# A change to a kernel

A Trainium2 kernel in raw Bass. Each change is traced through the code before it is run; then its result is given, and at the end why.

## The inputs

From the reference program:

~~~python
kernel_name = 'mk_conv_seq_d2_conv_nchw192_9d1003'
~~~

The reference program's inputs, by name, type and shape:

~~~text
x: float32 [4, 192, 128, 128]
L0_conv_g1: float32 [192]
L0_conv_b1: float32 [192]
L0_conv_w_qkv: float32 [576, 192, 1, 1]
L0_conv_w_dw: float32 [576, 1, 3, 3]
L0_conv_temp: float32 [6, 1, 1]
L0_conv_w_head: float32 [6, 6, 3, 3]
L0_conv_w_proj: float32 [192, 192, 1, 1]
L0_conv_g2: float32 [192]
L0_conv_b2: float32 [192]
L0_conv_w_fc1: float32 [384, 192]
L0_conv_b_fc1: float32 [384]
L0_conv_w_fc2: float32 [192, 384]
L0_conv_b_fc2: float32 [192]
L0_conv_w_sa: float32 [1, 192, 3, 3]
L0_conv_b_sa: float32 [1]
L1_conv_ln_w: float32 [192]
L1_conv_ln_b: float32 [192]
L1_conv_in_proj_w: float32 [384, 192]
L1_conv_conv_w: float32 [192, 1, 3, 3]
L1_conv_conv_b: float32 [192]
L1_conv_x_proj_w: float32 [4, 20, 192]
L1_conv_dt_proj_w: float32 [4, 192, 12]
L1_conv_dt_proj_b: float32 [4, 192]
L1_conv_A_log: float32 [4, 192, 4]
L1_conv_Ds: float32 [4, 192]
L1_conv_out_norm_w: float32 [192]
L1_conv_out_norm_b: float32 [192]
L1_conv_out_proj_w: float32 [192, 192]
~~~

## The kernel

This version passes the check below. Parts that the changes do not touch are left out, as marked.

~~~python
import concourse.bass as bass
from concourse import mybir
from contextlib import ExitStack
import numpy as np
FP32 = mybir.dt.float32
BF16 = mybir.dt.bfloat16
ALU = mybir.AluOpType
ACT = mybir.ActivationFunctionType
AXX = mybir.AxisListType.X
B, C, HH, WW = 4, 192, 128, 128
L = HH * WW
P = 96
# ... lines 13 to 50 left out
def attention_statistics(nc, d):
    with ExitStack() as ctx:
# ... lines 53 to 62 left out
        PRODS = 6
        mean_w = sb("mean_w", [P, P])
        ones = sb("ones", [P, P])
        ident = sb("ident", [P, P])
# ... lines 67 to 148 left out
        loads = [(ident, d["ident"][0:P, 0:P]), (ln_gb, d["ln1_gb"]), (wqkv, d["wqkv"]), (wdw, d["wdw"]),
# ... lines 150 to 209 left out
        def _(pool):
# ... lines 211 to 221 left out
            def clear(rows):
                z = zeros[:, None, None, :].to_broadcast(rows.shape)
                nc.gpsimd.tensor_tensor(rows, z, z, ALU.add).then_inc(zeros_ready, 1)
            def sum_x(k):
                pool.wait_ge(x_loaded[k.p], (k.pairs + 1) * DMA)
                pool.wait_ge(mu_ready, k.q)
                nc.gpsimd.tensor_tensor(x_sum[:], x_in[k.p][:, 0], x_in[k.p][:, 1], ALU.add).then_inc(x_summed, 1)
            def sum_squares(k):
                pool.wait_ge(sq_ready, k.q + 1)
                pool.wait_ge(var_ready, k.q)
                nc.gpsimd.tensor_tensor(sq_sum[:], sq[:, 0], sq[:, 1], ALU.add).then_inc(sq_summed, 1)
# ... lines 233 to 236 left out
            def add(k, half, t):
                out = vc[k.p][:, 1] if half else qc[:]
                n = half * 9 + t
                if t == 1:
# ... lines 241 to 245 left out
                    first = prod[(n - 1) % PRODS][:]
                else:
                    pool.wait_ge(prod_ready, k.c * PTAPS + n + 1)
                    pool.wait_ge(add_seq, k.c * PSUMS + half * 8 + t - 1)
                    first = out
                nc.gpsimd.tensor_tensor(out, first, prod[n % PRODS][:], ALU.add).then_inc(add_seq, 1)
            def step(k):
# ... lines 253 to 259 left out
                if k.back(3).is_convolved:
                    add(k.back(3), 0, 1)
                if k.back(1).is_real:
                    sum_squares(k.back(1))
                if k.back(3).is_convolved:
                    for t in range(2, 9):
                        add(k.back(3), 0, t)
                    for t in range(1, 9):
                        add(k.back(3), 1, t)
            image_loop(pool, step, LATE, start)
        @block.vector
        def _(dve):
            dve.wait_ge(w_loaded, DMA * len(loads))
            for t in range(9):
                nc.vector.tensor_scalar(qdiag[:, t, :], ident[:], wdw[:, 0, t:t + 1], None, ALU.mult)
            for dx in range(3):
                nc.vector.tensor_tensor(head_w[:, :, 3 * dx:3 * dx + 3, :], head_w[:, :, 3 * dx:3 * dx + 3, :],
                                        head_mask[:], ALU.mult).then_inc(v_prep, 1)
            dve.wait_ge(v_prep, 3)
            hw = head_w[:].rearrange("p h (x y) c -> p h x y c", x=3)
            for h in range(2):
                nc.vector.tensor_tensor(head_conv[:, h], hw[:, h, :, 0, :], hw[:, h, :, 1, :], ALU.add).then_inc(v_prep, 1)
            dve.wait_ge(v_prep, 5)
            for h in range(2):
                last = nc.vector.tensor_tensor(head_conv[:, h], head_conv[:, h], hw[:, h, :, 2, :], ALU.add)
            last.then_inc(w_ready, 1)
            dve.wait_ge(w_ready, 2)
            def conv(k, tiles, op0):
                done = k.c * VTAPS + op0
                for t, (dy, dx) in enumerate(TAPS):
                    for h, (src, out) in enumerate(tiles):
                        window = raw[k.p][:, src, dy:dy + ROWS, dx:dx + WW]
                        w = wdw[:, src, t:t + 1]
                        if t == 0:
                            ins = nc.vector.tensor_scalar(out, window, w, None, ALU.mult)
                        else:
                            dve.wait_ge(conv_seq, done + len(tiles) * (t - 1) + h + 1)
                            ins = nc.vector.scalar_tensor_tensor(out, window, w, out, ALU.mult, ALU.add)
                        ins.then_inc(conv_seq, 1)
# ... lines 299 to 310 left out
            def normalize(k):
# ... lines 312 to 314 left out
                nc.vector.tensor_tensor(xc[k.p][:], xc[k.p][:], r, ALU.mult).then_inc(xr_done, 1)
# ... lines 316 to 319 left out
                for h in range(2):
                    last = nc.vector.tensor_scalar(x1[k.p][:, h], xc[k.p][:, h], ln_gb[:, h, 0:1], ln_gb[:, h, 1:2],
                                                   ALU.mult, ALU.add)
# ... lines 323 to 333 left out
            def end(b):
                n = [0]
                def link(ins):
                    n[0] += 1
                    ins.then_inc(fin_v, 1)
# ... lines 339 to 342 left out
                eye = ident[:].unsqueeze(1).broadcast_to([P, 2, P])
                nc.vector.tensor_tensor(dk[:], gram_ps[:, :, 2 * P:3 * P], eye, ALU.mult).then_inc(fin_v, 1)
                n[0] = 1
                dq_done = link(nc.vector.tensor_tensor(dq[:], gram_ps[:, :, 0:P], eye, ALU.mult))
# ... lines 347 to 364 left out
                for h in range(2):
                    last = nc.vector.tensor_scalar(gs[:, h], gs[:, h], nqs[:, h:h + 1], temp[:, h:h + 1],
                                                   ALU.mult, ALU.mult)
                k = link(last)
                after(k)
                k = link(nc.vector.tensor_tensor(s_pad[:, :, 1:HD + 1], gs[:], nks[:], ALU.mult))
# ... lines 371 to 373 left out
                link(nc.vector.tensor_scalar(mx[:], mx[:], -1.0, None, ALU.mult))
# ... lines 375 to 377 left out
                for h in range(2):
                    for j in range(3):
                        r = slice(32 * j, 32 * j + 32)
                        last = nc.vector.tensor_scalar(attn_bd[r, h, r], ex[r, h], sm[r, h:h + 1], None, ALU.mult)
# ... lines 382 to 388 left out
        def _(act):
# ... lines 390 to 400 left out
            def rows_above(k):
# ... lines 402 to 408 left out
                nc.scalar.copy(raw[k.p][:, :, 0:2, 1:WW + 1],
# ... lines 410 to 414 left out
            def take_qkv(k, tiles):
                for t in tiles:
                    act.wait_ge(qkv_ready, k.q * 6 + t + 1)
                    nc.scalar.copy(raw[k.p][:, t, 2:ROWS + 2, 1:WW + 1],
# ... lines 419 to 422 left out
            def take_q(k, i):
                act.wait_ge(gram_done, k.c)
                act.wait_ge(qt_ready, k.c * 2 + i + 1)
                nc.scalar.copy(qkt[:, 2 * i:2 * i + 2, :, 0, :], qt_ps[i][:]).then_inc(qt_evac, 1)
            def take_k(k, i):
                act.wait_ge(kt_ready, k.c * 2 + i + 1)
                nc.scalar.copy(qkt[:, 2 * i:2 * i + 2, :, 1, :], kt_ps[:]).then_inc(kt_evac, 1)
            def product(k, n):
# ... lines 431 to 433 left out
                added = lambda m: m // 9 * 8 + max(m % 9, 1)
                if n >= PRODS:
                    act.wait_ge(add_seq, k.c * PSUMS + added(n - PRODS))
                elif k.is_first:
                    act.wait_ge(add_seq, k.c * PSUMS)
                else:
                    act.wait_ge(add_seq, k.c * PSUMS - PSUMS + added(n + 18 - PRODS))
# ... lines 441 to 494 left out
        def _(pe):
            pe.wait_ge(w_ready, 2)
            pe.wait_ge(w_loaded, DMA * len(loads))
            def q_conv(k, i):
# ... lines 499 to 505 left out
                for r in range(2):
                    last = nc.tensor.transpose(qt_ps[i][:, r, 1], qc[:, 2 * i + r], ident[:])
                last.then_inc(qt_ready, 1)
            def k_transpose(k, i):
                pe.wait_ge(conv_seq, k.c * VTAPS + 18)
                pe.wait_ge(kt_evac, k.c * 2 + i)
                for r in range(2):
                    for h in range(2):
                        last = nc.tensor.transpose(kt_ps[:, r, h], kc[:, h, 2 * i + r], ident[:])
# ... lines 515 to 574 left out
def attention_and_mlp(nc, d):
    with ExitStack() as ctx:
# ... lines 577 to 611 left out
        y_ps = [ps(f"y_ps{p}", [P, NPX]) for p in range(2)]
# ... lines 613 to 668 left out
        def _(sp):
# ... lines 670 to 691 left out
            def place(b, s, first):
                if isinstance(s, int) and s < 0:
                    return None if first else (b - 1, s + CHUNKS)
# ... lines 695 to 697 left out
            def step(b, s, p, first, last):
                store_x2(b, s, p)
                if not (last and isinstance(s, int) and s + 2 >= CHUNKS):
                    load(*place(b, s + 2, first), p)
                at = place(b, s - 3, first)
                if at:
                    store_taps(*at, 1 - p)
                at = place(b, s - 2, first)
                if at:
                    store_y(*at, p)
            def image(b, first=False, last=False):
                sp.wait_ge(o_ready, b * CHUNKS)
                sp.dma_start(mt[:], d["mt"][b]).then_inc(mt_loaded, DMA)
                for s in range(4):
                    step(b, s, s % 2, first, last)
                with sp.Fori(2, CHUNKS // 2 - 1) as j:
                    for p in range(2):
                        step(b, j * 2 + p, p, first, last)
                for s in (CHUNKS - 2, CHUNKS - 1):
                    step(b, s, s % 2, first, last)
            for p in range(2):
                load(0, p, p, waits=False)
            image(0, first=True)
# ... lines 721 to 733 left out
        def _(pool):
# ... lines 735 to 738 left out
            def sum_squares(k):
                pool.wait_ge(sq_ready, k.q + 1)
                pool.wait_ge(var_ready, k.q)
                nc.gpsimd.tensor_tensor(sq_sum[:], sq[:, 0], sq[:, 1], ALU.add).then_inc(sq_summed, 1)
            def sum_x2(k):
                pool.wait_ge(x2_ready, k.q + 1)
                pool.wait_ge(mu_ready, k.q)
                nc.gpsimd.tensor_tensor(x2_sum[:], x2[k.p][:, 0], x2[k.p][:, 1], ALU.add).then_inc(x2_summed, 1)
# ... lines 747 to 753 left out
        def _(dve):
# ... lines 755 to 761 left out
            def add_x1(k):
# ... lines 763 to 766 left out
                nc.vector.tensor_tensor(x2[k.p][:], x1[k.p][:], o_ps[:], ALU.add).then_inc(x2_ready, 1)
            def normalize(k):
# ... lines 769 to 771 left out
                nc.vector.tensor_tensor(xn[k.p][:], xn[k.p][:], r, ALU.mult).then_inc(xr_done, 1)
# ... lines 773 to 775 left out
                for h in range(2):
                    last = nc.vector.tensor_scalar(xg[k.p][:, h], xn[k.p][:, h], ln_gb[:, h, 0:1], ln_gb[:, h, 1:2],
                                                   ALU.mult, ALU.add)
# ... lines 779 to 794 left out
        def _(act):
# ... lines 796 to 812 left out
            def gelu_y(k):
# ... lines 814 to 816 left out
                for h in range(2):
                    act.wait_ge(y_ready, k.q * 2 + h + 1)
                    nc.scalar.activation(y[k.p][:, h], y_ps[h][:], ACT.Gelu, bias=b2[:, h:h + 1]).then_inc(y_gelu, 1)
# ... lines 820 to 833 left out
        def _(pe):
# ... lines 835 to 860 left out
            def fc2(k, h):
                pe.wait_ge(h_gelu, k.q * 3 + 3)
                pe.wait_ge(y_gelu, k.q * 2)
                for t in range(3):
                    last = nc.tensor.matmul(y_ps[h][:], w2[:, t, P * h:P * h + P], hid[:, t], start=(t == 0), stop=(t == 2))
# ... lines 866 to 890 left out
DIRS, RANK, STATES = 4, 12, 4
NDT, NBC = DIRS * RANK, DIRS * 2 * STATES
def gate_and_scan_inputs(nc, d):
    with ExitStack() as ctx:
# ... lines 895 to 1039 left out
        def _(pool):
# ... lines 1041 to 1049 left out
            def clear(rows):
                z = zeros[:, None, None, :].to_broadcast(rows.shape)
                nc.gpsimd.tensor_tensor(rows, z, z, ALU.add).then_inc(zeros_ready, 1)
            def add_last_tap(k):
                pool.wait_ge(prod_ready, k.c + 1)
                pool.wait_ge(conv_seq, k.c * VTAPS + VTAPS)
                nc.gpsimd.tensor_tensor(acc[k.p][:], acc[k.p][:], prod[k.p][:], ALU.add).then_inc(tail_added, 1)
            def sum_squares(k):
                pool.wait_ge(sq_ready, k.q + 1)
                pool.wait_ge(var_ready, k.q)
                nc.gpsimd.tensor_tensor(sq_sum[:], sq[:, 0], sq[:, 1], ALU.add).then_inc(sq_summed, 1)
            def times_gate(k):
# ... lines 1062 to 1064 left out
                nc.gpsimd.tensor_tensor(y[k.p][:], y[k.p][:], g, ALU.mult).then_inc(gated, 1)
            def add_gated(k):
                pool.wait_ge(x4_stored[k.p], k.pairs * DMA)
                pool.wait_ge(gated, k.q + 1)
                nc.gpsimd.tensor_tensor(x4[k.p][:], x2[k.p][:], y[k.p][:], ALU.add).then_inc(x4_ready, 1)
                pool.wait_ge(x4_ready, k.q + 1)
                pool.wait_ge(mu_ready, k.q)
                nc.gpsimd.tensor_tensor(x4_sum[:], x4[k.p][:, 0], x4[k.p][:, 1], ALU.add).then_inc(x4_summed, 1)
# ... lines 1073 to 1092 left out
        def _(dve):
# ... lines 1094 to 1097 left out
            for h in range(2):
                last = nc.vector.tensor_scalar(w_in[:, h], w_in[:, h], ln_gb[:, h, 0:1], None, ALU.mult)
            last.then_inc(w_folded, 1)
            def conv(k, lo, hi):
# ... lines 1102 to 1104 left out
                for i in range(lo, hi):
# ... lines 1106 to 1108 left out
                    if t == 0:
                        ins = nc.vector.tensor_scalar(acc[k.p][:, h], window, w, None, ALU.mult)
                    else:
                        dve.wait_ge(conv_seq, k.c * VTAPS + i - 1)
                        ins = nc.vector.scalar_tensor_tensor(acc[k.p][:, h], window, w, acc[k.p][:, h], ALU.mult, ALU.add)
                    ins.then_inc(conv_seq, 1)
# ... lines 1115 to 1120 left out
            def normalize(k):
# ... lines 1122 to 1128 left out
                nc.vector.tensor_tensor(xg[k.p][:], xn[k.p][:], r, ALU.mult).then_inc(xg_ready, 1)
# ... lines 1130 to 1141 left out
        def _(act):
# ... lines 1143 to 1161 left out
            def rows_above(k):
# ... lines 1163 to 1168 left out
                nc.scalar.copy(raw[k.p][:, :, 0:2, 1:WW + 1],
# ... lines 1170 to 1202 left out
            def take_xd(k):
                act.wait_ge(xd_ready, k.c + 1)
                act.wait_ge(u_stored[k.p], k.c_pairs * U_DMAS * DMA)
                nc.scalar.copy(xd[k.p][:], xd_ps[0:NDT + NBC, :]).then_inc(xd_evac, 1)
# ... lines 1207 to 1288 left out
def split_and_turn(nc, d):
    with ExitStack() as ctx:
# ... lines 1291 to 1326 left out
        def _(sp):
            for g in range(2):
                for e in range(2):
                    at = 64 * g + 32 * e
                    sp.dma_start(rows[at:at + 32, :], by_order[g, e]).then_inc(loaded, DMA)
            for e in range(2):
                at = B * RANK * e
                sp.dma_start(dts[at:at + B * RANK, :], dt_order[e]).then_inc(dt_loaded, DMA)
            def step(n, p, j):
# ... lines 1336 to 1339 left out
                for g in range(2):
                    for e in range(2):
                        at = 64 * g + 32 * e
                        for k in range(3):
                            dst = d["bcs"][2 * e + g].rearrange("q (k r) n -> k q r n", k=3)[k]
                            sp.dma_start(dst[:, :, px], parts[p][at:at + 32, k, :]).then_inc(stored[p], DMA)
                sp.wait_ge(turned[p], j + 1)
                for e in range(2):
                    at = B * RANK * e
                    sp.dma_start(dt_order[e][:, px], dtt[p][at:at + B * RANK, :]).then_inc(dt_stored[p], DMA)
# ... lines 1350 to 1362 left out
        def _(act):
            act.wait_ge(loaded, 4 * DMA)
            def step(n, p, j):
                act.wait_ge(rested[p], j)
                nc.scalar.copy(flat[p][0:64, :], rows[0:64, bass.ds(n * SPLIT, SPLIT)]).then_inc(by_row[p], 1)
                act.wait_ge(rested[p], j + 1)
                act.wait_ge(stored[p], j * STORES * DMA)
                nc.scalar.copy(parts[p][:, 1, :], rest[p][:]).then_inc(middle[p], 1)
# ... lines 1371 to 1381 left out
                nc.vector.tensor_copy(parts[p][:, 0, :], flat[p][:]).then_inc(high[p], 1)
                dve.wait_ge(high[p], j + 1)
                dve.wait_ge(low[p], j)
                dve.wait_ge(middle[p], j)
                nc.vector.tensor_tensor(rest[p][:], flat[p][:], parts[p][:, 0, :], ALU.subtract).then_inc(rested[p], 1)
                dve.wait_ge(middle[p], j + 1)
                dve.wait_ge(rested[p], j + 1)
                nc.vector.tensor_tensor(parts[p][:, 2, :], rest[p][:], parts[p][:, 1, :], ALU.subtract).then_inc(low[p], 1)
            steps(dve, step)
UNIT = 512
UNITS = L // UNIT
GROUPS = UNITS // 4
TILES = B * C // 128
ORDER = [(0, False, False), (1, True, False), (3, True, True), (2, False, True)]
EXP_CAP = 2.0 ** 63
LOG_MAX = 88.72283
TINY = 2.0 ** -22
RATE_MAX = 2.0 ** 120
DT_MIN = 2.0 ** -113
def selective_scans(nc, d):
    with ExitStack() as ctx:
        def sb(name, shape, dt=FP32):
            return ctx.enter_context(nc.sbuf_tensor("d_" + name, shape, dt))
        def ps(name, shape):
            return ctx.enter_context(nc.psum_tensor("d_" + name, shape, FP32))
        sems = []
        ctx.callback(nc.all_engine_barrier)
        ctx.callback(nc.clear_and_free_semaphores, sems)
        def sem(name):
            sems.append(nc.alloc_semaphore("d_" + name))
            return sems[-1]
        def two(name):
            return [sem(f"{name}{p}") for p in range(2)]
        u = sb("u", [128, L])
        y = sb("y", [128, L])
        ident = sb("ident", [128, 128])
        sel = sb("sel", [6 * 2 * STATES, 2 * STATES, 128], BF16)
        w_dt = sb("w_dt", [2 * RANK, DIRS, 128])
        dt_bias = sb("dt_bias", [128, DIRS])
        a_log = sb("a_log", [128, DIRS * STATES])
        a = sb("a", [128, DIRS * STATES])
        skip = sb("skip", [128, DIRS])
        skip_sum = sb("skip_sum", [128, 1])
        zero = sb("zero", [128, 2])
        dts = [sb(f"dts{h}", [2 * RANK, 2 * UNIT]) for h in range(2)]
        bcs = [sb(f"bcs{h}", [6 * 2 * STATES, 2 * UNIT], BF16) for h in range(2)]
        ex = [sb(f"ex{p}", [128, UNIT]) for p in range(2)]
        dt = [sb(f"dt{p}", [128, UNIT]) for p in range(2)]
        du = [sb(f"du{p}", [128, UNIT]) for p in range(2)]
        da = [sb(f"da{p}", [128, STATES, UNIT]) for p in range(2)]
        h = [sb(f"h{p}", [128, STATES, UNIT]) for p in range(2)]
        hc = [sb(f"hc{p}", [128, STATES, UNIT]) for p in range(2)]
        sel32 = hc[0][0:6 * 2 * STATES, 0:2].rearrange("p a (b c) -> p (a b) c", c=128)
        raw_ps = ps("raw_ps", [128, UNIT])
        b_ps = [ps(f"b_ps{n}", [128, UNIT]) for n in range(STATES)]
        c_ps = [ps(f"c_ps{p}", [128, UNIT]) for p in range(2)]
        y_ps = ps("y_ps", [128, UNIT])
        const_ready = sem("const_ready")
        ident_loaded = sem("ident_loaded")
        w_loaded = sem("w_loaded")
        u_begun = sem("u_begun")
        u_loaded = sem("u_loaded")
        a_capped = sem("a_capped")
        sel_ready = sem("sel_ready")
        a_exp = sem("a_exp")
        a_ready = sem("a_ready")
        y_stored = sem("y_stored")
        xd_loaded = two("xd_loaded")
        raw_ready = two("raw_ready")
        e_ready = two("e_ready")
        clipped = two("clipped")
        ln_ready = two("ln_ready")
        dt_max = two("dt_max")
        dt_ready = two("dt_ready")
        du_ready = two("du_ready")
        da_ready = two("da_ready")
        b_ready = two("b_ready")
        dbu_ready = two("dbu_ready")
        scanned = two("scanned")
        c_ready = two("c_ready")
# ... lines 1462 to 1467 stand in the diff
        yv = d["ys"].rearrange("b c n -> (b c) n")
        class Unit:
            def __init__(self, t, o, j, i):
                self.t, self.o, self.j, self.i, self.p = t, o, j, i, i % 2
                self.first = isinstance(j, int) and j == 0 and i == 0
                self.direction, self.columns, self.reverse = ORDER[o]
                self.n = (t * len(ORDER) + o) * HALF + j * 2 + i // 2
                self.k = j * -4 + (UNITS - 1 - i) if self.reverse else j * 4 + i
                self.groups = (t * len(ORDER) + o) * GROUPS + j
                self.very_first = self.first and o == 0
            def following(self):
                if self.i < 3:
                    return Unit(self.t, self.o, self.j, self.i + 1)
                if isinstance(self.j, int) and self.j == GROUPS - 1:
                    return Unit(self.t, self.o + 1, 0, 0) if self.o + 1 < len(ORDER) else None
                return Unit(self.t, self.o, self.j + 1, 0)
            def loaded(self, x):
                at = (1 - self.p if self.reverse else self.p) * UNIT
                return x[self.i // 2][:, at:at + UNIT]
            def states(self, k):
                return self.n * STATES + k
            def before(self, k):
                if self.very_first:
                    return self.n * STATES
                return self.n * STATES + (k if self.p else k - STATES)
            def where(self, x):
# ... lines 1494 to 1499 stand in the diff
                return x[:, ::-1] if self.reverse else x
        def units(eng, body, start, end):
            with eng.Fori(0, PAIRS) as pair:
                with eng.Fori(0, TILES // PAIRS) as third:
                    t = pair * (TILES // PAIRS) + third
                    start(t, pair, third)
                    last = None
                    for o in range(len(ORDER)):
                        def group(j, before, after):
                            own = [before, *(Unit(t, o, j, i) for i in range(4)), after]
                            for i in range(4):
                                body(*own[i:i + 3])
                            return own[4]
                        group(0, last, Unit(t, o, 1, 0))
                        with eng.Fori(1, GROUPS - 1) as j:
                            group(j, Unit(t, o, j - 1, 3), Unit(t, o, j + 1, 0))
                        last = group(GROUPS - 1, Unit(t, o, GROUPS - 2, 3),
                                     Unit(t, o + 1, 0, 0) if o + 1 < len(ORDER) else None)
                    end(t, last)
        block = ctx.enter_context(nc.Block())
        @block.sync
        def _(sp):
            sp.dma_start(ident[:], d["ident"]).then_inc(ident_loaded, DMA)
# ... lines 1523 to 1530 stand in the diff
                    sp.dma_start(skip[:], d["skip"][third]).then_inc(w_loaded, DMA)
                    sp.dma_start(sel32, d["sel"][third]).then_inc(w_loaded, DMA)
# ... lines 1533 to 1539 stand in the diff
                        k = x.k if x.reverse else j * 4 + 2 * half
                        px = bass.ds(k * UNIT, 2 * UNIT)
                        if not (o == 0 and isinstance(j, int) and j == 0):
                            sp.wait_ge(c_ready[1], x.states(0) - STATES)
                        src = d["dts"][x.direction, bass.ds(pair * 2, 2), :, px]
                        sp.dma_start(dts[half][:], src.rearrange("i r n -> (i r) n")).then_inc(xd_loaded[half], DMA)
                        sp.dma_start(bcs[half][:], d["bcs"][x.direction, pair, :, px]).then_inc(xd_loaded[half], DMA)
                    for o in range(len(ORDER)):
                        stores = o == len(ORDER) - 1
                        for half in range(2):
                            load(o, 0, half)
                        if o == 0:
                            for at in range(U_CUT, L, U_CUT):
                                sp.dma_start(u[:, at:at + U_CUT],
                                             uv[bass.ds(t * 128, 128), at:at + U_CUT]).then_inc(u_loaded, DMA)
                        with sp.Fori(1, GROUPS) as j:
                            for half in range(2):
                                load(o, j, half)
                                if stores:
                                    store(Unit(t, o, j - 1, 2 * half))
                                    store(Unit(t, o, j - 1, 2 * half + 1))
                        if stores:
                            for i in range(4):
                                store(Unit(t, o, GROUPS - 1, i))
            sp.wait_ge(y_stored, TILES * UNITS * DMA)
        @block.gpsimd
        def _(pool):
            nc.gpsimd.memset(zero[:, 0:1], 0.0)
            nc.gpsimd.memset(zero[:, 1:2], 1.0).then_inc(const_ready, 1)
            def start(t, pair, third):
                pool.wait_ge(u_begun, (t + 1) * DMA)
                times_u(Unit(t, 0, 0, 0))
            def times_u(x):
                pool.wait_ge(dt_ready[x.p], x.n + 1)
                pool.wait_ge(dbu_ready[x.p], x.states(0))
                nc.gpsimd.tensor_tensor(x.shaped(du[x.p][:]), x.shaped(dt[x.p][:]), x.where(u),
                                        ALU.mult).then_inc(du_ready[x.p], 1)
            def times_c(x, n):
                pool.wait_ge(scanned[x.p], x.states(n + 1))
                pool.wait_ge(cs_ready[x.p], x.states(n + 1))
                nc.gpsimd.tensor_tensor(hc[x.p][:, n], h[x.p][:, n], hc[x.p][:, n], ALU.mult).then_inc(hc_ready[x.p], 1)
            def body(before, x, after):
                times_c(x, 0)
                times_c(x, 1)
                if x.o == 0 and x.i == 3 and isinstance(x.j, int) and x.j == 0:
                    pool.wait_ge(u_loaded, (x.t + 1) * 3 * DMA)
                if after:
                    times_u(after)
                times_c(x, 2)
                times_c(x, 3)
            units(pool, body, start, lambda t, last: None)
        @block.vector
        def _(dve):
            dve.wait_ge(const_ready, 1)
            def clip(x):
                dve.wait_ge(e_ready[x.p], x.n + 1)
                nc.vector.tensor_scalar(ex[x.p][:], ex[x.p][:], EXP_CAP, DT_MIN, ALU.min, ALU.max).then_inc(clipped[x.p], 1)
            def softplus(x):
                dve.wait_ge(ln_ready[x.p], x.n + 1)
                o = x.direction
                nc.vector.scalar_tensor_tensor(dt[x.p][:], raw_ps[:], dt_bias[:, o:o + 1], dt[x.p][:],
                                               ALU.add, ALU.max).then_inc(dt_max[x.p], 1)
            def softplus_tiny(x):
                dve.wait_ge(dt_max[x.p], x.n + 1)
                nc.vector.scalar_tensor_tensor(dt[x.p][:], dt[x.p][:], TINY, ex[x.p][:],
                                               ALU.max, ALU.min).then_inc(dt_ready[x.p], 1)
            def times_b(x, n):
                dve.wait_ge(b_ready[x.p], x.states(n + 1))
                dve.wait_ge(du_ready[x.p], x.n + 1)
                nc.vector.tensor_tensor(b_ps[n][:], b_ps[n][:], du[x.p][:], ALU.mult).then_inc(dbu_ready[x.p], 1)
            def scan(x, n):
                dve.wait_ge(dbu_ready[x.p], x.states(n + 1))
                dve.wait_ge(da_ready[x.p], x.states(n + 1))
                dve.wait_ge(hc_ready[x.p], x.states(0))
                initial = 0.0
                if not x.first:
                    dve.wait_ge(scanned[1 - x.p], x.before(n + 1))
                    end = 0 if x.reverse else UNIT - 1
# ... lines 1618 to 1634 stand in the diff
                dve.wait_ge(y_stored, t * UNITS * DMA)
                nc.vector.tensor_scalar(a_log[:], a_log[:], LOG_MAX, None, ALU.min).then_inc(a_capped, 1)
                nc.vector.tensor_copy(sel[:], sel32).then_inc(sel_ready, 1)
                nc.vector.reduce_sum(skip_sum[:], skip[:], axis=AXX)
                dve.wait_ge(a_exp, t + 1)
                nc.vector.tensor_scalar(a[:], a[:], RATE_MAX, -1.0, ALU.min, ALU.mult).then_inc(a_ready, 1)
                dve.wait_ge(a_ready, t + 1)
                x = Unit(t, 0, 0, 0)
                clip(x)
                softplus(x)
                softplus_tiny(x)
            def body(before, x, after):
                if x.o == 0 and x.i == 3 and isinstance(x.j, int) and x.j == 0:
                    dve.wait_ge(u_loaded, (x.t + 1) * 3 * DMA)
                times_b(x, 0)
                times_b(x, 1)
                scan(x, 0)
                if after:
                    clip(after)
                scan(x, 1)
                times_b(x, 2)
                times_b(x, 3)
                if after:
                    softplus(after)
# ... lines 1659 to 1667 stand in the diff
            nc.scalar.preload_act_table_set("natural_log_exp_and_others")
            def e_of(x):
                act.wait_ge(raw_ready[x.p], x.n + 1)
                act.wait_ge(dt_ready[x.p], x.n)
                o = x.direction
                nc.scalar.activation(ex[x.p][:], raw_ps[:], ACT.Exp, bias=dt_bias[:, o:o + 1]).then_inc(e_ready[x.p], 1)
            def ln_of(x):
                act.wait_ge(clipped[x.p], x.n + 1)
                act.wait_ge(du_ready[x.p], x.n)
                act.wait_ge(da_ready[x.p], x.states(0))
                nc.scalar.activation(dt[x.p][:], ex[x.p][:], ACT.Ln, bias=zero[:, 1:2]).then_inc(ln_ready[x.p], 1)
            def decay(x, n):
                act.wait_ge(dt_ready[x.p], x.n + 1)
                act.wait_ge(scanned[x.p], x.states(0))
                o = x.direction * STATES + n
                nc.scalar.activation(da[x.p][:, n], dt[x.p][:], ACT.Exp, scale=a[:, o:o + 1],
                                     bias=zero[:, 0:1]).then_inc(da_ready[x.p], 1)
            def copy_c(x, n):
# ... lines 1686 to 1691 stand in the diff
                nc.scalar.activation(a[:], a_log[:], ACT.Exp, bias=zero[:, 0:1]).then_inc(a_exp, 1)
                act.wait_ge(a_ready, t + 1)
                x = Unit(t, 0, 0, 0)
                e_of(x)
                ln_of(x)
            def body(before, x, after):
                if after:
                    e_of(after)
                decay(x, 0)
                decay(x, 1)
                copy_c(x, 0)
                if after:
# ... lines 1704 to 1713 stand in the diff
            def raw_dt(x):
                pe.wait_ge(xd_loaded[x.i // 2], (x.groups + 1) * 2 * DMA)
                pe.wait_ge(dt_max[1 - x.p], x.n if x.p == 0 else x.n + 1)
                nc.tensor.matmul(raw_ps[:], w_dt[:, x.direction], x.loaded(dts), start=True,
                                 stop=True).then_inc(raw_ready[x.p], 1)
            def spread_b(x, n):
                pe.wait_ge(scanned[1 - x.p], x.before(n + 1))
                nc.tensor.matmul(b_ps[n][:], sel[:, n], x.loaded(bcs), start=True, stop=True).then_inc(b_ready[x.p], 1)
            def spread_c(x, n):
                if n < 2:
                    pe.wait_ge(cs_ready[1 - x.p], x.before(n + 3))
                else:
                    pe.wait_ge(cs_ready[x.p], x.states(n - 1))
                nc.tensor.matmul(c_ps[n % 2][:], sel[:, STATES + n], x.loaded(bcs), start=True,
# ... lines 1728 to 1736 stand in the diff
                pe.wait_ge(sel_ready, t + 1)
                x = Unit(t, 0, 0, 0)
                raw_dt(x)
                spread_b(x, 0)
                spread_b(x, 1)
                raw_dt(x.following())
            def body(before, x, after):
                spread_b(x, 2)
                spread_b(x, 3)
                spread_c(x, 0)
                spread_c(x, 1)
                if before:
                    sum_y(before, 2)
                    sum_y(before, 3)
                spread_c(x, 2)
                spread_c(x, 3)
                if after:
                    spread_b(after, 0)
                    spread_b(after, 1)
                    if after.following():
                        raw_dt(after.following())
                sum_y(x, 0)
                sum_y(x, 1)
            def end(t, last):
                sum_y(last, 2)
                sum_y(last, 3)
            units(pe, body, start, end)
def output_projection(nc, d):
    with ExitStack() as ctx:
        def sb(name, shape, dt=FP32):
            return ctx.enter_context(nc.sbuf_tensor("e_" + name, shape, dt))
        def ps(name, shape):
            return ctx.enter_context(nc.psum_tensor("e_" + name, shape, FP32))
        sems = []
        ctx.callback(nc.all_engine_barrier)
        ctx.callback(nc.clear_and_free_semaphores, sems)
        def sem(name):
            sems.append(nc.alloc_semaphore("e_" + name))
            return sems[-1]
        mean_w = sb("mean_w", [P, P])
        ln_gb = sb("ln_gb", [P, 2, 2])
        w_out = sb("w_out", [P, 2, C])
        consts = sb("consts", [P, 2])
        DEEP = 4
        y = [sb(f"y{p}", [P, 2, NPX]) for p in range(DEEP)]
        sz = [sb(f"sz{p}", [P, 2, NPX]) for p in range(DEEP)]
        x4 = [sb(f"x4{p}", [P, 2, NPX]) for p in range(DEEP)]
        yn = [sb(f"yn{p}", [P, 2, NPX]) for p in range(DEEP)]
        yz = [sb(f"yz{p}", [P, 2, NPX]) for p in range(DEEP)]
        out = [sb(f"out{p}", [P, 2, NPX]) for p in range(DEEP)]
        y_sum = sb("y_sum", [P, NPX])
        sq = sb("sq", [P, 2, NPX])
        sq_sum = sb("sq_sum", [P, NPX])
        rstd = sb("rstd", [P, 2, NPX])
        stat_ps = [ps(f"stat_ps{i}", [P, NPX]) for i in range(2)]
        o_ps = [ps(f"o_ps{p}", [P, 2, NPX]) for p in range(2)]
        w_loaded = sem("w_loaded")
        w_ready = sem("w_ready")
        y_loaded = [sem(f"y_loaded{p}") for p in range(DEEP)]
        zx_loaded = [sem(f"zx_loaded{p}") for p in range(DEEP)]
        stored = [sem(f"stored{p}") for p in range(DEEP)]
        y_summed = sem("y_summed")
        sq_summed = sem("sq_summed")
        mu_ready = sem("mu_ready")
        yc_ready = sem("yc_ready")
        sq_ready = sem("sq_ready")
        var_ready = sem("var_ready")
        ln_done = sem("ln_done")
        r_ready = sem("r_ready")
        yr_done = sem("yr_done")
        yz_ready = sem("yz_ready")
        o_ready = sem("o_ready")
        out_ready = sem("out_ready")
        TOTAL = B * CHUNKS
        loads = [(ln_gb, d["ln4_gb"]), (w_out, d["w_out"])]
        yv, zv, x4v, ov = (d[k].rearrange("b (h p) n -> b p h n", h=2) for k in ("ys", "sz", "x4", "out"))
        class Chunk:
            def __init__(self, j, i):
                self.j, self.i, self.p = j, i, i % DEEP
                self.q = DEEP * j + i
# ... lines 1817 to 1831 left out
        def _(sp):
# ... lines 1833 to 1845 left out
            def turn(b, j, i, more):
                store(b, j * DEEP + i, i)
                for load, ahead in ((load_zx, DEEP), (load_y, 2 * DEEP - 1)):
# ... lines 1849 to 1851 left out
                    elif more:
# ... lines 1853 to 1871 left out
        def _(pool):
# ... lines 1873 to 1875 left out
            def sum_y(k):
                pool.wait_ge(y_loaded[k.p], (k.turn + 1) * DMA)
                pool.wait_ge(mu_ready, k.q)
                nc.gpsimd.tensor_tensor(y_sum[:], y[k.p][:, 0], y[k.p][:, 1], ALU.add).then_inc(y_summed, 1)
            def sum_squares(k):
                pool.wait_ge(sq_ready, k.q + 1)
                pool.wait_ge(var_ready, k.q)
                nc.gpsimd.tensor_tensor(sq_sum[:], sq[:, 0], sq[:, 1], ALU.add).then_inc(sq_summed, 1)
# ... lines 1884 to 1890 left out
        def _(dve):
# ... lines 1892 to 1898 left out
            def scale(k):
                dve.wait_ge(r_ready, k.q + 1)
                dve.wait_ge(yc_ready, k.q + 1)
                for h in range(2):
                    last = nc.vector.scalar_tensor_tensor(yn[k.p][:, h], yn[k.p][:, h], ln_gb[:, h, 0:1],
                                                          rstd[:, 1, :], ALU.mult, ALU.mult)
                last.then_inc(yr_done, 1)
            def add_x4(k):
# ... lines 1907 to 1909 left out
                nc.vector.tensor_tensor(out[k.p][:], x4[k.p][:], o_ps[k.i % 2][:], ALU.add).then_inc(out_ready, 1)
            def times_z(k):
# ... lines 1912 to 1915 left out
                for h in range(2):
                    last = nc.vector.scalar_tensor_tensor(yz[k.p][:, h], yn[k.p][:, h], ln_gb[:, h, 1:2],
                                                          sz[k.p][:, h], ALU.add, ALU.mult)
# ... lines 1919 to 1950 left out
        def _(pe):
# ... lines 1952 to 1963 left out
            def mean(k):
                pe.wait_ge(y_summed, k.q + 1)
# ... lines 1966 to 1981 left out
def layout(inputs):
# ... lines 1983 to 1988 left out
    out["ident"] = np.eye(128, dtype=np.float32)
# ... lines 1990 to 2016 left out
    two = np.zeros((3, 2, 12, 4, 128), np.float32)
    for t in range(3):
        for i in range(2):
            two[t, i][:, :, img[t] == i] = w_dt[:, t][:, img[t] == i].transpose(2, 0, 1)
    out["w_dt"] = two.reshape(3, 24, 4, 128)
# ... lines 2022 to 2033 left out
def build(nc, arrays):
# ... lines 2035 to 2038 left out
    for name, shape, dt in (("x1", image, FP32), ("v", image, FP32), ("mt", [B, P, 2, C], FP32), ("x2", image, FP32),
                            ("y", image, FP32), ("planes", [B, 9 * PLANE + 3], FP32), ("x4", image, FP32),
                            ("sz", image, FP32), ("u", image, FP32), ("dts", [DIRS, B, RANK, L], FP32),
                            ("bc", [DIRS, B, 2 * STATES, L], FP32),
                            ("bcs", [DIRS, PAIRS, 6 * 2 * STATES, L], BF16), ("ys", image, FP32)):
# ... lines 2044 to 2059 left out
~~~

## The check

Each version is built for the chip and then run in the instruction-level simulator with its race detector on. The run must end, and the outputs must be finite and agree with the reference within bounds. A version can fail by a data race, a semaphore race, a deadlock, NaN or inf, wrong values, a read of memory that it has not written, or a refusal by the build. The simulator fills memory that was never written with NaN and refuses most reads of bytes that still belong to an earlier tile.

## Change 1, to the kernel above

~~~diff
--- before.py
+++ after.py
@@ -1462,6 +1462,7 @@
         cs_ready = two("cs_ready")
         hc_ready = two("hc_ready")
         y_summed = two("y_summed")
+        y_begun = two("y_begun")
         y_added = two("y_added")
         W_DMAS, HALF, U_CUT = 5, UNITS // 2, L // 4
         uv = d["u"].rearrange("b c n -> (b c) n")
@@ -1494,6 +1495,10 @@
                 if self.columns:
                     return x[:].rearrange("p (h w) -> p w h", w=WW)[:, bass.ds(self.k * (UNIT // HH), UNIT // HH), :]
                 return x[:, bass.ds(self.k * UNIT, UNIT)]
+            def begun(self, k=0):
+                return (self.t + self.o) * HALF + (self.j * 2 + self.i // 2 + k)
+            def added(self, k=0):
+                return (self.t * 3 + (self.o - 1)) * HALF + (self.j * 2 + self.i // 2 + k)
             def shaped(self, x):
                 return x.rearrange("p (w h) -> p w h", h=HH) if self.columns else x
             def run(self, x):
@@ -1523,8 +1528,8 @@
             with sp.Fori(0, PAIRS) as pair:
                 with sp.Fori(0, TILES // PAIRS) as third:
                     t = pair * (TILES // PAIRS) + third
-                    sp.wait_ge(y_added[1], t * len(ORDER) * HALF)
-                    sp.wait_ge(y_added[0], t * len(ORDER) * HALF)
+                    sp.wait_ge(y_added[1], t * 3 * HALF)
+                    sp.wait_ge(y_added[0], t * 3 * HALF)
                     sp.dma_start(w_dt[:], d["w_dt"][third]).then_inc(w_loaded, DMA)
                     sp.dma_start(dt_bias[:], d["dt_bias"][third]).then_inc(w_loaded, DMA)
                     sp.dma_start(a_log[:], d["a_log"][third]).then_inc(w_loaded, DMA)
@@ -1533,7 +1538,7 @@
                     sp.dma_start(u[:, 0:U_CUT], uv[bass.ds(t * 128, 128), 0:U_CUT]).then_inc(u_begun, DMA)
                     def store(x):
                         px = bass.ds(x.k * UNIT, UNIT)
-                        sp.wait_ge(y_added[x.p], x.n + 1)
+                        sp.wait_ge(y_added[x.p], x.added(1))
                         sp.dma_start(yv[bass.ds(t * 128, 128), px], y[:, px]).then_inc(y_stored, DMA)
                     def load(o, j, half):
                         x = Unit(t, o, j, 2 * half + 1)
@@ -1618,17 +1623,11 @@
                     initial = h[1 - x.p][:, n, end:end + 1]
                 nc.vector.tensor_tensor_scan(x.run(h[x.p][:, n]), x.run(da[x.p][:, n]), x.run(b_ps[n][:]), initial,
                                              ALU.mult, ALU.add).then_inc(scanned[x.p], 1)
-            def add_y(x):
-                dve.wait_ge(y_summed[x.p], x.states(STATES))
-                at, new = x.where(y), x.shaped(y_ps[:])
-                if x.first and x.o:
-                    dve.wait_ge(y_added[1], x.n)
-                    dve.wait_ge(y_added[0], x.n)
-                if x.o == 0:
-                    ins = nc.vector.scalar_tensor_tensor(at, x.where(u), skip_sum[:], new, ALU.mult, ALU.add)
-                else:
-                    ins = nc.vector.tensor_tensor(at, at, new, ALU.add)
-                ins.then_inc(y_added[x.p], 1)
+            def begin_y(x):
+                if not x.o:
+                    dve.wait_ge(y_summed[x.p], x.states(STATES))
+                    nc.vector.scalar_tensor_tensor(x.where(y), x.where(u), skip_sum[:], y_ps[:], ALU.mult,
+                                                   ALU.add).then_inc(y_begun[x.p], 1)
             def start(t, pair, third):
                 dve.wait_ge(w_loaded, (t + 1) * W_DMAS * DMA)
                 dve.wait_ge(u_begun, (t + 1) * DMA)
@@ -1659,9 +1658,9 @@
                     softplus_tiny(after)
                 scan(x, 2)
                 if before:
-                    add_y(before)
+                    begin_y(before)
                 scan(x, 3)
-            units(dve, body, start, lambda t, last: add_y(last))
+            units(dve, body, start, lambda t, last: None)
         @block.scalar
         def _(act):
             act.wait_ge(const_ready, 1)
@@ -1686,6 +1685,10 @@
                 act.wait_ge(c_ready[x.p], x.states(n + 1))
                 act.wait_ge(y_summed[x.p], x.states(0))
                 nc.scalar.copy(hc[x.p][:, n], c_ps[n % 2][:]).then_inc(cs_ready[x.p], 1)
+            def take_y(x):
+                if x.o:
+                    act.wait_ge(y_summed[x.p], x.states(STATES))
+                    nc.scalar.copy(x.where(y), x.shaped(y_ps[:])).then_inc(y_added[x.p], 1)
             def start(t, pair, third):
                 act.wait_ge(w_loaded, (t + 1) * W_DMAS * DMA)
                 act.wait_ge(a_capped, t + 1)
@@ -1704,10 +1707,12 @@
                     ln_of(after)
                 copy_c(x, 1)
                 decay(x, 2)
+                if before:
+                    take_y(before)
                 decay(x, 3)
                 copy_c(x, 2)
                 copy_c(x, 3)
-            units(act, body, start, lambda t, last: None)
+            units(act, body, start, lambda t, last: take_y(last))
         @block.tensor
         def _(pe):
             pe.wait_ge(ident_loaded, DMA)
@@ -1728,9 +1733,18 @@
                                  stop=True).then_inc(c_ready[x.p], 1)
             def sum_y(x, n):
                 if n == 0:
-                    pe.wait_ge(y_added[1 - x.p], x.n if x.p == 0 else x.n + 1)
+                    if x.o == 0 or x.o == 1 and x.first:
+                        pe.wait_ge(y_begun[1 - x.p], x.begun(x.p))
+                    else:
+                        pe.wait_ge(y_added[1 - x.p], x.added(x.p))
+                    if x.o:
+                        if x.first and x.o == 1:
+                            pe.wait_ge(y_begun[0], x.begun())
+                        elif x.first:
+                            pe.wait_ge(y_added[0], x.added())
+                        nc.tensor.matmul(y_ps[:], ident[:], x.where(y), start=True, stop=False)
                 pe.wait_ge(hc_ready[x.p], x.states(n + 1))
-                nc.tensor.matmul(y_ps[:], ident[:], hc[x.p][:, n], start=(n == 0),
+                nc.tensor.matmul(y_ps[:], ident[:], hc[x.p][:, n], start=(n == 0 and not x.o),
                                  stop=(n == STATES - 1)).then_inc(y_summed[x.p], 1)
             def start(t, pair, third):
                 pe.wait_ge(w_loaded, (t + 1) * W_DMAS * DMA)
~~~

### Trace

1. Hunks in order.
- `y_begun = two("y_begun")`: two more semaphores.
- `begun(k)` and `added(k)`: wait values from t, o, j, i.
- SP tile-start waits: `y_added` thresholds go from `t * len(ORDER) * HALF` to `t * 3 * HALF`.
- SP `store`: waits for `x.added(1)`.
- DVE: `add_y` is replaced by `begin_y`, for o = 0 only. It writes y from u, `skip_sum` and `y_ps`, and increments `y_begun`.
- DVE body and end: `begin_y(before)`, nothing at the end.
- ACT: `take_y` for o ≥ 1 copies `y_ps` to y and increments `y_added`. It sits after `decay(x, 2)` and at the end.
- PE `sum_y`: new waits, a seed matmul `ident` × `x.where(y)` into `y_ps`, and a changed `start`.

2. Arithmetic of the sum. The old code did y = u·skip + S0, then y += S. Now o = 0 is the same. For o ≥ 1 the PE puts old y into `y_ps` with `start=True, stop=False`, and the four `hc` matmuls use `start=(n == 0 and not x.o)`, which is False. For o = 0, n = 0 still starts the group. The Trainium skill's PSUM page says a first matmul clears the bits and overwrites, and later ones accumulate where the bit is set. The seed covers all 512 columns and 128 partitions, so ACT copies out y + S. Nothing else shares the bank: raw 1, b 4, c 2, y 1 make 8. Values agree.

3. Counts. HALF = 16, TILES = 6. `y_begun[p]` gains 16 per tile, `y_added[p]` gains 48.
- t=0, o=0, unit 0: wait `y_begun[1]` ≥ 0. Unit 1: `begun(1)` = 1 on `y_begun[0]`, met by unit 0. Unit 2: `begun(0)` = 1 on `y_begun[1]`, met by unit 1.
- Middle, j=3, i=2, o=0: `begun(0)` = 7 on parity 1. Units 1, 3, ..., 13 are seven units, the last being the previous one.
- o=1 first: `begun(0)` = (0+1)·16 = 16 on `y_begun[1]`, and 16 on `y_begun[0]`: all of o = 0.
- o=1 unit 1: `added(1)` = 1 on `y_added[0]`, met by unit 0.
- o=2 first: `added(0)` = 16 on both parities. o=3 first: 32.
- Last unit, t=5: the store waits (15+2)·16 + 15 + 1 = 288 = 6·48. All are exact.

4. Is `y_ps` protected at the tile edge? At t=1, o=0 first, PE waits for `y_begun[1]` ≥ 16, met long before. The previous reader of `y_ps` is ACT's `take_y(last)`. PE's `start` has `pe.wait_ge(w_loaded, (t + 1) * W_DMAS * DMA)`, and SP issues those loads only after `sp.wait_ge(y_added[1], t * 3 * HALF)` = 48, which `take_y(last)` (parity 1) supplies as its 48th. The overwrite is therefore ordered after the read through SP.

5. y as a seed source. o=1 reads columns, so it needs all rows of o = 0; both parity waits at 16 supply that. Within o=1, unit x reads its four columns after waiting for the previous unit's `take_y`. ACT writes unit x's columns only after `act.wait_ge(y_summed[x.p], x.states(STATES))`. The increment is on a matmul issued after the seed, and the tensor page states matmuls complete in program order, so the seed's read is over. Reads and writes of interleaved columns never overlap in time. At o=2, 3 the parity waits cover the full previous pass.

6. y between tiles. DVE `start` still has `dve.wait_ge(y_stored, t * UNITS * DMA)` before any `begin_y`; the stores follow `take_y`, which follows the seeds. ACT's o=1 writes follow the DVE writes through `y_begun`, PE and `y_summed`. In o=3, SP reads a row block after `added(1)` while ACT writes a different block. Closed.

7. Waits lost with `add_y`. DVE no longer waits for `y_summed` in o ≥ 1. Do other DVE writes rest on it? `scan` writes h after `hc_ready[x.p]` ≥ `states(0)`; `b_ps` has `b_ready`; dt and ex lean on `ln_ready` and `e_ready`, whose producers wait for the other readers. `skip_sum` and `a` are rewritten only after `w_loaded`, hence after all 48 per parity, by which time ACT has finished its decays. `u` is reloaded after `y_added`, and its readers DVE and Pool come before that through `y_begun` and `hc_ready`. `sel32` lies in `hc[0]`; PE's reads precede the same counts.

8. Can ACT in `take_y(before)` stall in a ring? It needs PE's `sum_y(before, 3)` in body x, which follows `spread_b(x,2/3)` (scans of before), `spread_c(x,0/1)` (needs `copy_c(before,2/3)`), and `hc_ready` of before. All of these come from work earlier than ACT's position. PE's next stop, `spread_c(x, 2)`, needs `copy_c(x,0)`, also earlier on ACT. DVE `scan(x,3)` waits for `decay(x,3)` behind `take_y`; no item `take_y` needs stands behind that scan. Pool's `times_u(x)` in body(before) needs `softplus_tiny(x)`, already past.

9. PE at pass edges. For o=1 first, `sum_y(x,0)` needs DVE `begin_y(before)` after `scan(x,2)`, which needs `decay(x,2)` and `times_b(x,2)`, both fed by earlier PE work. `begin_y(before)` itself needs `y_summed` of before, issued earlier in the same PE body. ACT's `take_y(before)` there has o = 0 and issues nothing. For o=2 first, PE needs `take_y(before)` after `decay(x,2)`, likewise free. The last unit is taken by `take_y(last)` after PE's `end`. No cycle.

10. Operand legality. ACT reads PSUM and writes SBUF in fp32; both sides are `[128,4,128]` in columns through `shaped`. The seed's moving operand is fp32 SBUF with 512 columns; in column passes it is `[128,4,128]` with element steps 1 and 128, partitions still in dim 0, into a flat `y_ps[:]` of 512. The encoding holds such steps. Whether the builder demands equal ranks for a matmul is not stated by the Trainium skill; the free sizes agree at 512. The start offset is a register expression, the same form `x.where(u)` gives other engines. `begin_y` drops `shaped`, harmless as o=0 has columns False.

11. Semaphore ownership. `y_begun` is incremented by DVE alone, `y_added` by ACT alone, both in order; both join `sems` for clearing after the barrier. `begun` is used only where o is 0, or 1 with first; `added` only with o ≥ 1. No ambiguous wait.

12. Weighing: no order or count is found open. The riskiest access is the PE read of y by columns, closed by `pe.wait_ge(y_begun[0], x.begun())` with its partner on parity 1. The remaining doubt is the builder's view of a three-dimensional moving operand with a flat output. The forecast is a pass.

Verdict before the run: it passes the check (chance of passing: 84 in 100).

### Result

The version passed the check.

## Why change 1 passed

A near version read memory that it had not written, or went out of bounds:

~~~text
RuntimeError: Attempt to read data for sbuf tensor d_y (id: 136) accessed memory that's potentially conflicting with
  - t_dts (line 1292, 
~~~

From that version to this one:

~~~diff
--- before.py
+++ after.py
@@ -1497,5 +1497,5 @@
                 return x[:, bass.ds(self.k * UNIT, UNIT)]
             def begun(self, k=0):
-                return self.t * HALF + (self.j * 2 + self.i // 2 + k)
+                return (self.t + self.o) * HALF + (self.j * 2 + self.i // 2 + k)
             def added(self, k=0):
                 return (self.t * 3 + (self.o - 1)) * HALF + (self.j * 2 + self.i // 2 + k)
~~~

The weakest place is the first unit of pass o = 1. Its seed `nc.tensor.matmul(y_ps[:], ident[:], x.where(y), start=True, stop=False)` reads y by columns, so four columns cross every row block that o = 0 wrote. `pe.wait_ge(y_begun[1 - x.p], x.begun(x.p))` and `pe.wait_ge(y_begun[0], x.begun())` guard it. With `(self.t + self.o) * HALF` and HALF = 16, both thresholds at t = 0 are 16, which is every `begin_y` of the pass (32 units, 16 per parity).

The near version had `self.t * HALF`, so both thresholds were 0 and passed at once. Parity 0 was still covered, because unit 31's `sum_y` had waited for `y_begun[0]` ≥ 16. The parity-1 `begin_y` of unit 31 was not. The seed could then read its share of that unit's block of y (four image columns in each of four rows, 16 of the 512 elements) before DVE wrote it. The message fits: a read of `d_y` met bytes still held by `t_dts`, an earlier tensor. The unit is derived from the code; the message does not name it. The same missing wait would let the seed overwrite `y_ps` while `begin_y` reads it (not run as a separate fault).

The deciding rule comes from the code: an engine may read y only after a wait that covers its last writer. The message shows what the missing wait led to: the read of `d_y` came before its last writer had written.

The trace in hindsight. Step 3 decided it, with 16 on both parities at the first unit of o = 1; step 5 tied that count to the column read. Recounted: j = 3, i = 2 gives 7, met by units 1 to 13 of odd index; the last store waits for 17·16 + 16 = 288 = 6·48; the banks add to 8. Step 10 left open whether the builder takes a `[128,4,128]` moving operand with a flat `y_ps[:]`; the pass settles that for the build and the simulator, and a chip run was not made. Step 4's tile-edge argument rests on printed waits.

To carry over. When an accumulation into SBUF is split between two engines with a semaphore each, evaluate the wait threshold at the first unit of each pass with real numbers, above all where the access order turns from rows to columns and one read touches every earlier write.
